# A change to a kernel

A Trainium2 kernel in raw Bass. Each change is traced through the code before it is run; then its result is given, and at the end why.

## The inputs

From the reference program:

~~~python
kernel_name = 'mk_seq_preln_d1_jaxref_r8_b95a69'
~~~

The reference program's inputs, by name, type and shape:

~~~text
L0_attn_x: float32 [4, 512, 128]
L0_attn_ln_g: float32 [128]
L0_attn_ln_b: float32 [128]
L0_attn_W_in: float32 [128, 512]
L0_attn_conv_w: float32 [256, 4]
L0_attn_conv_b: float32 [256]
L0_attn_W_xp: float32 [256, 40]
L0_attn_W_dt: float32 [8, 256]
L0_attn_b_dt: float32 [256]
L0_attn_A_log: float32 [256, 16]
L0_attn_D_param: float32 [256]
L0_attn_W_out: float32 [256, 128]
L0_attn_res_scale: float32 [1]
L0_ffn_t_emb: float32 [4, 128]
L0_ffn_sw1: float32 [128, 256]
L0_ffn_sb1: float32 [256]
L0_ffn_sw3: float32 [128, 256]
L0_ffn_sb3: float32 [256]
L0_ffn_sw2: float32 [256, 128]
L0_ffn_sb2: float32 [128]
L0_ffn_w1: float32 [8, 128, 128]
L0_ffn_b1: float32 [8, 128]
L0_ffn_w2: float32 [8, 128, 128]
L0_ffn_b2: float32 [8, 128]
~~~

## The kernel

This version passes the check below. Parts that the changes do not touch are left out, as marked.

~~~python
import concourse.bass as bass
from concourse import mybir
from contextlib import ExitStack
SEQS, T, D = 4, 512, 128
E, N, R, TAPS = 256, 16, 8, 4
HALF = 2
CH = T // 128
EXPERTS, CLASS = 8, T // 8
HID = 256
VECS = 2 + 5 * HALF + EXPERTS
VECS1 = 2 + 2 * HALF
EPS = 1e-5
KEEP = T + TAPS - 1
STATES = 2
RING = 4
WARM = 16
DECAYS, DRIVES, HCS, CS, BANKS = 8, 4, 3, 2, 4
LEAD = 2
AHEAD = 6
ROW_C, ROW_B, ROW_DT, ROWS, SPLIT = (0, 32, 64), 16, 96, 104, 96
FIRST = {
    "PE": [("warm", 0), ("cols", 0), ("tr1", 0), ("u0a", 0), ("u0b", 0), ("u1a", 0), ("u1b", 0), ("z0", 0), ("z1", 0),
           ("xd", 0), ("tr1_1", 0), ("dt", 0), ("tr1_2", 0), ("tr1_3", 0)],
    "ACT": [("cols", 0), ("xn", 0), ("tr1", 0), ("u0", 0), ("u1", 0), ("z0", 0), ("z1", 0), ("log_exp", 0), ("xd", 0),
            ("soft", 0)],
    "DVE": [("ln1", 0), ("weights", 0), ("cols", 0), ("ln1", 1), ("ln1", 2), ("ln1", 3), ("csel", 0), ("xres", 0),
            ("xn", 1), ("xn", 2), ("xn", 3), ("tr1_1", 0), ("mid", 0), ("tr1_2", 0), ("tr1_3", 0), ("soft", 0)],
    "POOL": [("fac1", 0), ("csel", 0), ("fac1", 1), ("rest", 0), ("low", 0)],
    "SP": [("b_out", 0)],
}
EARLY = {
    "PE": {8: ["cols2"], 9: ["bias"]},
    "DVE": {1: ["xres1"], 2: ["xres2"], 3: ["xres3"], 10: ["cols2"], 11: ["bias"]},
    "ACT": {}, "POOL": {}, "SP": {},
}
PROJ = {
    "PE": {0: ["u0a"], 1: ["u0b"], 2: ["u1a"], 3: ["u1b"], 5: ["z0", "z1"], 6: ["xd"], 7: ["dt"]},
    "ACT": {4: ["u0", "u1"], 6: ["z0", "z1"], 7: ["xd"], 8: ["relu", "exp"], 9: ["ln", "mid"]},
    "DVE": {9: ["cor"]},
    "POOL": {8: ["rest"], 10: ["sum"], 11: ["dt"], 12: ["wdt"], 13: ["low"]},
    "SP": {7: ["b_out"]},
}
FFN = {
    "PE": {0: ["y"], 4: ["wo"], 8: ["tr2"], 10: ["s0", "s1"], 11: ["g0", "g1"], 12: ["eu0", "eu1"], 13: ["fo0"],
# ... lines 45 to 47 left out
    "POOL": {1: ["gate"], 7: ["fac2"], 9: ["x1b"]},
    "SP": {21: ["store"]},
}
LOW_AFTER = next(n for n, steps in PROJ["POOL"].items() if "low" in steps)
OPENS = {"cols": ["cols"], "cols2": ["cols2"], "bias": ["bias"], "tr1": ["tr1"], "u0a": ["u0"], "u1a": ["u1"], "z0": ["z0"], "z1": ["z1"],
         "xd": ["xd"], "dt": ["dt0", "dt1"], "wo": ["wo"], "tr2": ["tr2"], "s0": ["s0"], "s1": ["s1"], "g0": ["g0"],
         "g1": ["g1"], "eu0": ["eu0"], "eu1": ["eu1"], "fo0": ["fo"], "bt": ["bt"]}
def order(engine):
    yield from FIRST[engine]
    for b in range(SEQS):
        for n in range(N):
            yield ("unit", b, n)
            if b == 0:
                yield from ((s, 0) for s in EARLY[engine].get(n, []))
            if b > 1:
                yield from ((s, b - 2) for s in FFN[engine].get(n + N, []))
            if b > 0:
                yield from ((s, b - 1) for s in FFN[engine].get(n, []))
            if b < SEQS - 1:
                yield from ((s, b + 1) for s in PROJ[engine].get(n, []))
    for n in range(2 * N):
        yield from ((s, SEQS - 2) for s in FFN[engine].get(n + N, []))
        yield from ((s, SEQS - 1) for s in FFN[engine].get(n, []))
def bank_uses():
    names = [(name, item[1]) for item in order("PE") if item[0] in OPENS for name in OPENS[item[0]]]
    return {name: u for u, name in enumerate(names)}
def experts_of(j):
    return [(11 * j + 7919 * k) % EXPERTS for k in range(2)]
def classes_of(e):
    return [next(j for j in range(8) if experts_of(j)[k] == e) for k in range(2)]
def build(nc, x, ln_g, ln_b, W_in, conv_w, conv_b, W_xp, W_dt, b_dt, A_log, D_param, W_out, res_scale,
          sw1, sb1, sw3, sb3, sw2, sb2, w1, b1, w2, b2, route, out):
    f32, bf16 = mybir.dt.float32, mybir.dt.bfloat16
    ALU, ACT = mybir.AluOpType, mybir.ActivationFunctionType
    USES = bank_uses()
    b_scratch = nc.dram_tensor("b_scratch", (SEQS, N, T), f32, kind="Internal").ap()
    with ExitStack() as ctx:
        def sb(name, shape, dt=f32):
            return ctx.enter_context(nc.sbuf_tensor(name, shape, dt))
        def ps(name, shape):
            return ctx.enter_context(nc.psum_tensor(name, shape, f32))
        def sem(name):
            return ctx.enter_context(nc.semaphore(name))
        ident = sb("ident", [128, 128])
        sel = sb("sel", [SPLIT, N])
        csel = sb("csel", [SPLIT, N, 128], bf16)
        vec_rows, vec_rows2 = sb("vec_rows", [VECS1, 128]), sb("vec_rows2", [VECS - VECS1, 128])
        cols = sb("cols", [128, VECS])
        g_col, b_col = cols[:, 0:1], cols[:, 1:2]
# ... lines 97 to 100 left out
        xp_in = sb("xp_in", [128, HALF, R + 2 * N])
        w_xp = sb("w_xp", [128, HALF, ROWS])
# ... lines 103 to 115 left out
        xnT = sb("xnT", [128, SEQS, KEEP])
        u2, gz = sb("u2", [128, 2, HALF, T]), sb("gz", [128, 2, HALF, T])
        small = sb("small", [ROWS, 2, T])
        cparts = sb("cparts", [SPLIT, 2, T], bf16)
        crest = sb("crest", [SPLIT, T])
        cmid = sb("cmid", [SPLIT, T], bf16)
        bexp, brelu, bln, bcor = (sb(n, [128, HALF, T]) for n in ("bexp", "brelu", "bln", "bcor"))
        dt, wdt = sb("dt", [128, 2, HALF, T]), sb("wdt", [128, 2, HALF, T])
        bbc = sb("bbc", [128, RING * STATES, T])
        decay = sb("decay", [128, DECAYS, T])
        drive = sb("drive", [128, DRIVES, HALF, T])
        h = sb("h", [128, 2, HALF, T])
        hc = sb("hc", [128, HCS, HALF, T])
        xn = hc[:, 0:2].rearrange("p r h t -> p (r h t)").rearrange("p (b c d) -> p b c d", b=SEQS, c=CH)
        yd, yg = sb("yd", [128, HALF, T]), sb("yg", [128, HALF, T])
        taps = yd[:, :, :].rearrange("p h t -> p (h t)").rearrange("p (e k) -> p e k", k=TAPS)
        w_e2 = yg[:, :, :].rearrange("p h t -> p (h t)").rearrange("p (e c) -> p e c", e=EXPERTS)
        x1, x1b = sb("x1", [128, CH, D]), sb("x1b", [128, CH, D])
        xn2, xT = sb("xn2", [128, CH, D]), sb("xT", [128, T])
        hs1, hs = sb("hs1", [128, HALF, T]), sb("hs", [128, HALF, T])
        he = sb("he", [128, EXPERTS, 2 * CLASS])
        fo = hs1[:, 0]
        res = sb("res", [128, 2, CH, D])
        cbc = [ps(f"cbc{i}", [128, T]) for i in range(CS)]
        yacc = ps("yacc", [128, HALF, T])
        bank = [ps(f"bank{i}", [128, T]) for i in range(BANKS)]
        early = [yacc[:, 0, :], yacc[:, 1, :], cbc[0][:, :]]
        x_in = [sem(f"x_in{b}") for b in range(SEQS)]
        in_vecs, in_vecs2, in_w_in, in_w_mid, in_w_scan, in_w_ffn = (
            sem(n) for n in ("in_vecs", "in_vecs2", "in_w_in", "in_w_mid", "in_w_scan", "in_w_ffn"))
        const_ok, pad_ok, conv_ok, xpz_ok, xpw_ok = (sem(n) for n in ("const_ok", "pad_ok", "conv_ok", "xpz_ok", "xpw_ok"))
        a_ok, aneg_ok, e2h_ok, bias_ok, cols_ok = (sem(n) for n in ("a_ok", "aneg_ok", "e2h_ok", "bias_ok", "cols_ok"))
        cols2_ok, sel_ok, early_ok = (sem(n) for n in ("cols2_ok", "sel_ok", "early_ok"))
        stat1_ok, mv1_ok, fac1_ok, facr_ok, stat2_ok, mv2_ok, fac2_ok = (
            sem(n) for n in ("stat1_ok", "mv1_ok", "fac1_ok", "facr_ok", "stat2_ok", "mv2_ok", "fac2_ok"))
        pool_chain = sem("pool_chain")
        xn_ok, xres_ok, xnT_ok, u2_ok, gz_ok = (sem(n) for n in ("xn_ok", "xres_ok", "xnT_ok", "u2_ok", "gz_ok"))
        small_ok, hi_ok, rest_ok, mid_ok, low_ok = (sem(n) for n in ("small_ok", "hi_ok", "rest_ok", "mid_ok", "low_ok"))
        b_out = sem("b_out")
        bbc_in = [sem(f"bbc_in{i}") for i in range(RING)]
        babs_ok, brelu_ok, bexp_ok, bln_ok = (sem(n) for n in ("babs_ok", "brelu_ok", "bexp_ok", "bln_ok"))
        bcor_ok, bcor2_ok, bsum_ok, dt_ok, wdt_ok = (sem(n) for n in ("bcor_ok", "bcor2_ok", "bsum_ok", "dt_ok", "wdt_ok"))
        filled = sem("filled")
        freed = [sem(f"freed{i}") for i in range(BANKS)]
        decay_ok, drive_ok, scan_ok, hc_ok, cbc_ok, yacc_ok = (
            sem(n) for n in ("decay_ok", "drive_ok", "scan_ok", "hc_ok", "cbc_ok", "yacc_ok"))
        yd_ok, yg_ok, x1_ok, x1b_ok, xn2_ok, xT_ok = (sem(n) for n in ("yd_ok", "yg_ok", "x1_ok", "x1b_ok", "xn2_ok", "xT_ok"))
        hs1_ok, hs_ok, he_ok, fo_ok, res_ok = (sem(n) for n in ("hs1_ok", "hs_ok", "he_ok", "fo_ok", "res_ok"))
        stored = sem("stored")
        def tokens(v):
            return v.rearrange("(i c jj) d -> jj i c d", c=CH, jj=2)
        def softplus_end(eng, on, s, b, hfs=slice(0, HALF)):
            halves, done = hfs.stop - hfs.start, 2 * b + hfs.stop
            if s == "sum":
                eng.wait_ge(bcor2_ok, done)
                eng.wait_ge(brelu_ok, done)
                on.tensor_tensor(out=brelu[:, hfs, :], in0=brelu[:, hfs, :], in1=bcor[:, hfs, :],
                                 op=ALU.add).then_inc(bsum_ok, halves)
            elif s == "dt":
                eng.wait_ge(bln_ok, done)
                eng.wait_ge(bsum_ok, done)
                on.tensor_tensor(out=dt[:, b % 2, hfs], in0=bln[:, hfs, :], in1=brelu[:, hfs, :],
                                 op=ALU.add).then_inc(dt_ok, halves)
            else:
                eng.wait_ge(dt_ok, done)
                if b == 0:
                    eng.wait_ge(u2_ok, 2)
                on.tensor_tensor(out=wdt[:, b % 2, hfs], in0=dt[:, b % 2, hfs], in1=u2[:, b % 2, hfs],
                                 op=ALU.mult).then_inc(wdt_ok, halves)
        def second_part(eng, copy, b):
            eng.wait_ge(rest_ok, b + 1)
            copy(cparts[32:64, b % 2], crest[32:64, :]).then_inc(mid_ok, 1)
            copy(cmid[64:96, :], crest[64:96, :]).then_inc(mid_ok, 1)
        def gate(eng, on, b):
            eng.wait_ge(yd_ok, 2 * (b + 1))
            if b == 0:
                eng.wait_ge(e2h_ok, 1)
            if b >= 1:
                eng.wait_ge(x1_ok, b)
            on.tensor_tensor(out=yg[:, :, :], in0=yd[:, :, :], in1=gz[:, b % 2], op=ALU.mult).then_inc(yg_ok, 1)
        def drives(g):
            return g + 2
        block = ctx.enter_context(nc.Block())
        @block.sync
        def _(sp):
# ... lines 201 to 213 left out
            sp.dma_start(w_out[:, :, :], W_out.rearrange("(h p) d -> p h d", p=128)).then_inc(in_w_ffn, 16)
            sp.dma_start(w_s1[:, :], sw1).then_inc(in_w_ffn, 16)
            sp.dma_start(w_s3[:, :], sw3).then_inc(in_w_ffn, 16)
            sp.dma_start(w_s2[:, :, :], sw2.rearrange("(h p) d -> p h d", p=128)).then_inc(in_w_ffn, 16)
            sp.dma_start(w_e1[:, :, :], w1.rearrange("e c h -> c e h")).then_inc(in_w_ffn, 16)
            sp.dma_start(w_e2, w2.rearrange("e h c -> h e c")).then_inc(in_w_ffn, 16)
            sp.dma_start(rs_col[:, :], res_scale.partition_broadcast(128)).then_inc(in_w_ffn, 16)
            def load_b(g):
                b, n = divmod(g, N)
                if g >= RING * STATES:
                    sp.wait_ge(drive_ok, drives(g + STATES - RING * STATES - 1))
                at = g % (RING * STATES)
                sp.dma_start(bbc[:, at:at + STATES, :].rearrange("p n t -> p (n t)"),
                             b_scratch[b, n:n + STATES, :].rearrange("n t -> (n t)").partition_broadcast(128))\
                  .then_inc(bbc_in[g // STATES % RING], 16)
            for item in order("SP"):
                if item[0] == "unit":
                    g = N * item[1] + item[2] + AHEAD
                    if g % STATES == 0 and g < N * SEQS:
                        load_b(g)
                if item[0] == "b_out":
                    b = item[1]
                    sp.wait_ge(small_ok, b + 1)
                    sp.dma_start(b_scratch[b], small[ROW_B:ROW_B + N, b % 2, :]).then_inc(b_out, 16)
                    sp.wait_ge(b_out, 16 * (b + 1))
                    if b == 0:
                        for g in range(0, AHEAD, STATES):
                            load_b(g)
                if item[0] == "store":
                    b = item[1]
                    sp.wait_ge(res_ok, b + 1)
                    for jj in range(2):
                        sp.dma_start(tokens(out[b])[jj], res[64 * jj:64 * jj + 64, b % 2]).then_inc(stored, 16)
            sp.wait_ge(stored, 32 * SEQS)
        @block.gpsimd
        def _(pool):
            chain, tt = [0], nc.gpsimd.tensor_tensor
            def link(ins):
                chain[0] += 1
                ins.then_inc(pool_chain, 1)
                pool.wait_ge(pool_chain, chain[0])
# ... lines 255 to 265 left out
            def factors(mv, seqs, k):
                f = [tiny[:, k + i, seqs, :] for i in range(8)]
                link(tt(out=f[0], in0=mv[:, seqs, :, 1], in1=k_eps[:, seqs, :], op=ALU.add))
                link(tt(out=f[1], in0=f[0], in1=k_mhalf[:, seqs, :], op=ALU.pow))
                link(tt(out=f[2], in0=mv[:, seqs, :, 0], in1=k_mone[:, seqs, :], op=ALU.mult))
                return f
            def unit(g):
                b, n = divmod(g, N)
                if n == 0:
                    pool.wait_ge(wdt_ok, 2 * (b + 1))
                if g % STATES == 0:
                    pool.wait_ge(bbc_in[g // STATES % RING], 16 * (g // STATES // RING + 1))
                if g >= DRIVES:
                    pool.wait_ge(scan_ok, 2 * (g - DRIVES + 1))
                nc.gpsimd.tensor_tensor(out=drive[:, g % DRIVES], in0=wdt[:, b % 2],
                                        in1=bbc[:, g % (RING * STATES), :].unsqueeze(1).broadcast_to([128, HALF, T]),
                                        op=ALU.mult).then_inc(drive_ok, 1)
            for item in order("POOL"):
                s, b = item[0], item[1]
                if s == "unit":
                    g = N * b + item[2]
                    if g == 0:
                        pool.wait_ge(bbc_in[0], 16)
                        for hf in range(HALF):
                            pool.wait_ge(wdt_ok, hf + 1)
                            nc.gpsimd.tensor_tensor(out=drive[:, 0, hf], in0=wdt[:, 0, hf], in1=bbc[:, 0, :],
                                                    op=ALU.mult).then_inc(drive_ok, 1)
                        for ahead in range(1, LEAD):
                            unit(ahead)
                    if g + LEAD < N * SEQS:
                        unit(g + LEAD)
                elif s == "csel":
                    link(nc.gpsimd.memset(sel[:, :], 0.0))
                    for q in ROW_C:
                        ins = nc.gpsimd.affine_select(out=sel[:, :], in_=sel[:, :], compare_op=ALU.not_equal,
                                                      fill=1.0, base=-q, pattern=[[-1, N]], channel_multiplier=1)
                        if q == ROW_C[-1]:
                            ins.then_inc(sel_ok, 1)
                        else:
                            link(ins)
                elif s == "fac1":
                    seqs = slice(0, 1) if b == 0 else slice(1, SEQS)
                    pool.wait_ge(mv1_ok, CH if b == 0 else CH * SEQS)
                    f = factors(mv1, seqs, 0)
                    link(tt(out=f[3], in0=f[1], in1=f[1], op=ALU.mult))
# ... lines 311 to 313 left out
                    link(tt(out=f[7], in0=f[6], in1=f[1], op=ALU.mult))
                    tt(out=tiny[:, 12, seqs, :], in0=f[7], in1=f[2], op=ALU.mult).then_inc(fac1_ok, 1)
                    tt(out=tiny[:, 13, seqs, :], in0=f[1], in1=k_one[:, seqs, :], op=ALU.add)
                    tt(out=tiny[:, 14, seqs, :], in0=f[1], in1=f[2], op=ALU.mult).then_inc(facr_ok, 1)
                elif s == "rest":
                    pool.wait_ge(hi_ok, b + 1)
                    tt(out=crest[:, :], in0=small[0:SPLIT, b % 2], in1=cparts[:, b % 2],
                       op=ALU.subtract).then_inc(rest_ok, 1)
                elif s == "low":
                    pool.wait_ge(rest_ok, b + 1)
                    if b > 0:
                        pool.wait_ge(drive_ok, drives(N * (b - 1) + LOW_AFTER + LEAD))
                    pool.wait_ge(mid_ok, 2 * (b + 1))
                    tt(out=cparts[64:96, b % 2], in0=crest[64:96, :], in1=cmid[64:96, :],
                       op=ALU.subtract).then_inc(low_ok, 1)
                    pool.wait_ge(low_ok, b + 1)
                elif s in ("sum", "dt", "wdt") and b > 0:
                    softplus_end(pool, nc.gpsimd, s, b)
                elif s == "gate" and b < SEQS - 1:
                    gate(pool, nc.gpsimd, b)
                elif s == "fac2":
                    pool.wait_ge(mv2_ok, CH * (b + 1))
                    f = factors(mv2, slice(b, b + 1), 8)
                    tt(out=f[3], in0=f[1], in1=f[2], op=ALU.mult).then_inc(fac2_ok, 1)
# ... lines 338 to 344 left out
        def _(act):
# ... lines 346 to 350 left out
            def full(step, b):
                u = USES[step, b]
                act.wait_ge(filled, u + 1)
                return bank[u % BANKS], u % BANKS
            def log_exp():
                nc.scalar.preload_act_table_set("natural_log_exp_and_others")
            def decays(g):
                b, n = divmod(g, N)
                for hf in range(HALF):
                    if n == 0:
                        act.wait_ge(dt_ok, 2 * b + hf + 1)
                    r = 2 * g + hf
                    if r >= DECAYS:
                        act.wait_ge(scan_ok, r - DECAYS + 1)
                    fn(decay[:, r % DECAYS, :], dt[:, b % 2, hf, :], ACT.Exp,
                       scale=a_neg[:, hf, n:n + 1]).then_inc(decay_ok, 1)
            for item in order("ACT"):
                s, b = item[0], item[1]
# ... lines 369 to 414 left out
                elif s == "xd":
                    m, k = full(s, b)
                    fn(small[:, b % 2], m[0:ROWS, :], ACT.Identity).then_inc(small_ok, 1)
                    act.wait_ge(small_ok, b + 1)
                    act.sem_inc(freed[k], 1)
                    fn(cparts[:, b % 2], small[0:SPLIT, b % 2], ACT.Identity).then_inc(hi_ok, 1)
                elif s == "mid":
                    second_part(act, nc.scalar.copy, b)
                elif s in ("soft", "relu", "exp", "ln"):
                    for hfs in ([slice(0, 1), slice(1, 2)] if b == 0 else [slice(0, HALF)]):
                        halves, done = hfs.stop - hfs.start, 2 * b + hfs.stop
# ... lines 426 to 474 left out
        def _(pe):
            mm = nc.tensor.matmul
            def take(step, b):
                u = USES[step, b]
                if u >= BANKS:
                    pe.wait_ge(freed[u % BANKS], u // BANKS)
                return bank[u % BANKS]
            def accumulate(g):
                b, n = divmod(g, N)
                pe.wait_ge(hc_ok, g + 1)
                if n == 0 and b >= 1:
                    pe.wait_ge(yd_ok, 2 * b)
                for hf in range(HALF):
                    ins = mm(yacc[:, hf, :], ident[:, :], hc[:, g % HCS, hf], start=(n == 0), stop=(n == N - 1))
                ins.then_inc(yacc_ok, 1)
            def broadcast(g):
                b, n = divmod(g, N)
                if n == 0:
                    pe.wait_ge(low_ok, b + 1)
                    pe.wait_ge(mid_ok, 2 * (b + 1))
                if g >= CS:
                    pe.wait_ge(hc_ok, g - CS + 1)
                mm(cbc[g % CS][:, :], csel[:, n, :], cparts[:, b % 2], start=True, stop=True).then_inc(cbc_ok, 1)
            for item in order("PE"):
                s, b = item[0], item[1]
                if s == "unit":
                    n = item[2]
                    g = N * b + n
                    if g == 0:
                        pe.wait_ge(const_ok, 2)
                        pe.wait_ge(xnT_ok, SEQS)
                        broadcast(0)
                    if g + 1 < N * SEQS:
                        broadcast(g + 1)
                    if n >= 1:
                        accumulate(g - 1)
                elif s == "warm":
                    pe.wait_ge(const_ok, 1)
                    for i in range(WARM):
                        mm(cbc[1][:, 0:128], ident[:, :], ident[:, :], start=True, stop=True)
                elif s == "cols":
                    pe.wait_ge(in_vecs, 16 * 4)
                    nc.tensor.transpose(take(s, b)[:, 0:VECS1], vec_rows[:, :], ident[0:VECS1, 0:VECS1]).then_inc(filled, 1)
                elif s == "cols2":
                    pe.wait_ge(in_vecs2, 16 * 4)
                    rows = VECS - VECS1
                    nc.tensor.transpose(take(s, b)[:, 0:rows], vec_rows2[:, :], ident[0:rows, 0:rows]).then_inc(filled, 1)
# ... lines 522 to 554 left out
                elif s in ("z0", "z1"):
                    m = take(s, b)
                    hf = int(s[1])
                    mm(m[:, :], w_in[:, E + hf * 128:E + (hf + 1) * 128], xnT[:, b, TAPS - 1:],
                       start=True, stop=True).then_inc(filled, 1)
                elif s == "xd":
                    m = take(s, b)
                    if b == 0:
                        pe.wait_ge(xpw_ok, 9 + 1)
                    pe.wait_ge(u2_ok, 2 * (b + 1))
                    for hf in range(HALF):
                        ins = mm(m[0:ROWS, :], w_xp[:, hf, :], u2[:, b % 2, hf], start=(hf == 0), stop=(hf == 1))
                    ins.then_inc(filled, 1)
                elif s == "dt":
                    pe.wait_ge(small_ok, b + 1)
                    for hf in range(HALF):
                        m = take(f"dt{hf}", b)
# ... lines 572 to 626 left out
        def _(dve):
            v = nc.vector
            def full(step, b):
                u = USES[step, b]
                dve.wait_ge(filled, u + 1)
                return bank[u % BANKS], u % BANKS
            def stats(src, stat, mv, stat_ok, mv_ok, b):
                for c in range(CH):
                    v.bn_stats(out=stat[:, b, c, :], in_=src[:, c, :]).then_inc(stat_ok, 1)
                for c in range(CH):
                    dve.wait_ge(stat_ok, CH * b + c + 1)
                    v.bn_aggr(out=mv[:, b, c, :], in_=stat[:, b, c, :]).then_inc(mv_ok, 1)
            def correction(b, hfs=slice(0, HALF)):
                halves, done = hfs.stop - hfs.start, 2 * b + hfs.stop
                dve.wait_ge(bexp_ok, done)
                v.tensor_scalar(bcor[:, hfs, :], bexp[:, hfs, :], 1.0, 1.0, ALU.add, ALU.subtract).then_inc(bcor_ok, halves)
                dve.wait_ge(bcor_ok, done)
                v.tensor_tensor(out=bcor[:, hfs, :], in0=bexp[:, hfs, :], in1=bcor[:, hfs, :],
                                op=ALU.subtract).then_inc(bcor2_ok, halves)
            v.memset(w_xp[:, :, :], 0.0).then_inc(xpz_ok, 1)
            for item in order("DVE"):
                s, b = item[0], item[1]
                if s == "unit":
                    n = item[2]
                    g = N * b + n
                    if g > 0:
                        dve.wait_ge(drive_ok, drives(g))
                    for hf in range(HALF):
                        r = 2 * g + hf
                        dve.wait_ge(decay_ok, r + 1)
                        if g == 0:
                            dve.wait_ge(drive_ok, hf + 1)
                        v.tensor_tensor_scan(h[:, g % 2, hf, :], decay[:, r % DECAYS, :], drive[:, g % DRIVES, hf], 0.0,
                                             ALU.mult, ALU.add).then_inc(scan_ok, 1)
                    dve.wait_ge(scan_ok, 2 * g + 2)
                    dve.wait_ge(cbc_ok, g + 1)
                    if g == 0:
                        dve.wait_ge(early_ok, SEQS - 1)
                    if g >= HCS:
                        dve.wait_ge(yacc_ok, g - HCS + 1)
                    v.tensor_tensor(out=hc[:, g % HCS], in0=h[:, g % 2],
                                    in1=cbc[g % CS][:, :].unsqueeze(1).broadcast_to([128, HALF, T]),
                                    op=ALU.mult).then_inc(hc_ok, 1)
                elif s == "ln1":
                    dve.wait_ge(x_in[b], 32)
                    stats(xin[:, b], stat1, mv1, stat1_ok, mv1_ok, b)
                elif s == "weights":
                    dve.wait_ge(in_w_in, 32)
                    for k in range(TAPS):
                        ins = v.tensor_tensor(out=w_conv[:, k, :], in0=w_in[:, 0:E], in1=taps[:, :, k], op=ALU.mult)
                    ins.then_inc(conv_ok, 1)
                    dve.wait_ge(in_w_mid, 32)
                    dve.wait_ge(xpz_ok, 1)
                    for hf in range(HALF):
                        for q in ROW_C:
                            v.tensor_copy(w_xp[:, hf, q:q + N], xp_in[:, hf, R + N:R + 2 * N]).then_inc(xpw_ok, 1)
                        v.tensor_copy(w_xp[:, hf, ROW_B:ROW_B + N], xp_in[:, hf, R:R + N]).then_inc(xpw_ok, 1)
                        v.tensor_copy(w_xp[:, hf, ROW_DT:ROWS], xp_in[:, hf, 0:R]).then_inc(xpw_ok, 1)
                    dve.wait_ge(a_ok, 1)
                    v.tensor_scalar(a_neg[:, :, :], a_exp[:, :, :], -1.0, None, ALU.mult).then_inc(aneg_ok, 1)
                elif s == "cols":
                    m, k = full(s, b)
                    v.tensor_copy(cols[:, 0:VECS1], m[:, 0:VECS1]).then_inc(cols_ok, 1)
                    dve.wait_ge(cols_ok, 1)
                    dve.sem_inc(freed[k], 1)
                elif s == "cols2":
                    m, k = full(s, b)
                    v.tensor_copy(cols[:, VECS1:VECS], m[:, 0:VECS - VECS1]).then_inc(cols2_ok, 1)
                    dve.wait_ge(cols2_ok, 1)
                    dve.sem_inc(freed[k], 1)
                elif s == "csel":
                    dve.wait_ge(sel_ok, 1)
                    v.tensor_copy(csel[:, :, :], sel[:, :].unsqueeze(2).broadcast_to([SPLIT, N, 128])).then_inc(const_ok, 1)
                elif s == "xn":
                    dve.wait_ge(fac1_ok, 2)
                    for c in range(CH):
# ... lines 703 to 705 left out
                elif s in ("tr1_1", "tr1_2", "tr1_3"):
                    q = int(s[4:])
                    dve.wait_ge(early_ok, q)
                    v.tensor_scalar(xnT[:, q, TAPS - 1:].rearrange("p (i j) -> p j i", j=8),
                                    early[q - 1].rearrange("p (j i) -> p j i", j=8), g_col, b_col,
                                    ALU.mult, ALU.add).then_inc(xnT_ok, 1)
                elif s == "mid":
                    second_part(dve, v.tensor_copy, b)
                elif s in ("xres", "xres1", "xres2", "xres3"):
                    q = int(s[4:] or 0)
                    dve.wait_ge(facr_ok, min(q, 1) + 1)
# ... lines 717 to 784 left out
_INS = ['L0_attn_x', 'L0_attn_ln_g', 'L0_attn_ln_b', 'L0_attn_W_in', 'L0_attn_conv_w', 'L0_attn_conv_b',
# ... lines 786 to 788 left out
def kernel(**inputs):
# ... lines 790 to 795 left out
    for name in _INS:
        a = _np.ascontiguousarray(inputs[name])
        arrays[f"in_{name}_dram"] = a
        args.append(nc.dram_tensor(f"in_{name}_dram", a.shape, _mybir.dt.from_np(a.dtype), kind="ExternalInput").ap())
    route = _np.zeros((EXPERTS + 1, CH, 128), _np.float32)
    for j in range(8):
        at = slice(64 * (j % 2), 64 * (j % 2) + 64)
# ... lines 803 to 806 left out
    args.append(nc.dram_tensor("route_dram", route.shape, _mybir.dt.float32, kind="ExternalInput").ap())
    args.append(nc.dram_tensor("out_0_dram", (SEQS, T, D), _mybir.dt.float32, kind="ExternalOutput").ap())
# ... lines 809 to 812 left out
~~~

## The check

Each version is built for the chip and then run in the instruction-level simulator with its race detector on. The run must end, and the outputs must be finite and agree with the reference within bounds. A version can fail by a data race, a semaphore race, a deadlock, NaN or inf, wrong values, a read of memory that it has not written, or a refusal by the build. The simulator fills memory that was never written with NaN and refuses most reads of bytes that still belong to an earlier tile.

## Change 1, to the kernel above

~~~diff
--- before.py
+++ after.py
@@ -14,19 +14,19 @@
 STATES = 2
 RING = 4
 WARM = 16
-DECAYS, DRIVES, HCS, CS, BANKS = 8, 4, 3, 2, 4
+DECAYS, DRIVES, HCS, BANKS = 8, 4, 3, 4
 LEAD = 2
 AHEAD = 6
-ROW_C, ROW_B, ROW_DT, ROWS, SPLIT = (0, 32, 64), 16, 96, 104, 96
+ROW_DT, ROWS = 2 * N, 2 * N + R
 FIRST = {
     "PE": [("warm", 0), ("cols", 0), ("tr1", 0), ("u0a", 0), ("u0b", 0), ("u1a", 0), ("u1b", 0), ("z0", 0), ("z1", 0),
            ("xd", 0), ("tr1_1", 0), ("dt", 0), ("tr1_2", 0), ("tr1_3", 0)],
     "ACT": [("cols", 0), ("xn", 0), ("tr1", 0), ("u0", 0), ("u1", 0), ("z0", 0), ("z1", 0), ("log_exp", 0), ("xd", 0),
             ("soft", 0)],
-    "DVE": [("ln1", 0), ("weights", 0), ("cols", 0), ("ln1", 1), ("ln1", 2), ("ln1", 3), ("csel", 0), ("xres", 0),
-            ("xn", 1), ("xn", 2), ("xn", 3), ("tr1_1", 0), ("mid", 0), ("tr1_2", 0), ("tr1_3", 0), ("soft", 0)],
-    "POOL": [("fac1", 0), ("csel", 0), ("fac1", 1), ("rest", 0), ("low", 0)],
-    "SP": [("b_out", 0)],
+    "DVE": [("ln1", 0), ("weights", 0), ("cols", 0), ("ln1", 1), ("ln1", 2), ("ln1", 3), ("xres", 0),
+            ("xn", 1), ("xn", 2), ("xn", 3), ("tr1_1", 0), ("tr1_2", 0), ("tr1_3", 0), ("soft", 0)],
+    "POOL": [("fac1", 0), ("fac1", 1)],
+    "SP": [("bc_out", 0)],
 }
 EARLY = {
     "PE": {8: ["cols2"], 9: ["bias"]},
@@ -35,10 +35,10 @@
 }
 PROJ = {
     "PE": {0: ["u0a"], 1: ["u0b"], 2: ["u1a"], 3: ["u1b"], 5: ["z0", "z1"], 6: ["xd"], 7: ["dt"]},
-    "ACT": {4: ["u0", "u1"], 6: ["z0", "z1"], 7: ["xd"], 8: ["relu", "exp"], 9: ["ln", "mid"]},
+    "ACT": {4: ["u0", "u1"], 6: ["z0", "z1"], 7: ["xd"], 8: ["relu", "exp"], 9: ["ln"]},
     "DVE": {9: ["cor"]},
-    "POOL": {8: ["rest"], 10: ["sum"], 11: ["dt"], 12: ["wdt"], 13: ["low"]},
-    "SP": {7: ["b_out"]},
+    "POOL": {10: ["sum"], 11: ["dt"], 12: ["wdt"]},
+    "SP": {7: ["bc_out"]},
 }
 FFN = {
     "PE": {0: ["y"], 4: ["wo"], 8: ["tr2"], 10: ["s0", "s1"], 11: ["g0", "g1"], 12: ["eu0", "eu1"], 13: ["fo0"],
@@ -48,7 +48,6 @@
     "POOL": {1: ["gate"], 7: ["fac2"], 9: ["x1b"]},
     "SP": {21: ["store"]},
 }
-LOW_AFTER = next(n for n, steps in PROJ["POOL"].items() if "low" in steps)
 OPENS = {"cols": ["cols"], "cols2": ["cols2"], "bias": ["bias"], "tr1": ["tr1"], "u0a": ["u0"], "u1a": ["u1"], "z0": ["z0"], "z1": ["z1"],
          "xd": ["xd"], "dt": ["dt0", "dt1"], "wo": ["wo"], "tr2": ["tr2"], "s0": ["s0"], "s1": ["s1"], "g0": ["g0"],
          "g1": ["g1"], "eu0": ["eu0"], "eu1": ["eu1"], "fo0": ["fo"], "bt": ["bt"]}
@@ -80,7 +79,7 @@
     f32, bf16 = mybir.dt.float32, mybir.dt.bfloat16
     ALU, ACT = mybir.AluOpType, mybir.ActivationFunctionType
     USES = bank_uses()
-    b_scratch = nc.dram_tensor("b_scratch", (SEQS, N, T), f32, kind="Internal").ap()
+    bc_scratch = nc.dram_tensor("bc_scratch", (SEQS, N, 2, T), f32, kind="Internal").ap()
     with ExitStack() as ctx:
         def sb(name, shape, dt=f32):
             return ctx.enter_context(nc.sbuf_tensor(name, shape, dt))
@@ -89,8 +88,6 @@
         def sem(name):
             return ctx.enter_context(nc.semaphore(name))
         ident = sb("ident", [128, 128])
-        sel = sb("sel", [SPLIT, N])
-        csel = sb("csel", [SPLIT, N, 128], bf16)
         vec_rows, vec_rows2 = sb("vec_rows", [VECS1, 128]), sb("vec_rows2", [VECS - VECS1, 128])
         cols = sb("cols", [128, VECS])
         g_col, b_col = cols[:, 0:1], cols[:, 1:2]
@@ -116,13 +113,10 @@
         xnT = sb("xnT", [128, SEQS, KEEP])
         u2, gz = sb("u2", [128, 2, HALF, T]), sb("gz", [128, 2, HALF, T])
         small = sb("small", [ROWS, 2, T])
-        cparts = sb("cparts", [SPLIT, 2, T], bf16)
-        crest = sb("crest", [SPLIT, T])
-        cmid = sb("cmid", [SPLIT, T], bf16)
         bexp, brelu, bln, bcor = (sb(n, [128, HALF, T]) for n in ("bexp", "brelu", "bln", "bcor"))
         dt, wdt = sb("dt", [128, 2, HALF, T]), sb("wdt", [128, 2, HALF, T])
-        bbc = sb("bbc", [128, RING * STATES, T])
-        decay = sb("decay", [128, DECAYS, T])
+        bcbc = sb("bcbc", [128, RING * STATES, 2, T])
+        decay_sb = sb("decay_sb", [128, DECAYS - 2, T])
         drive = sb("drive", [128, DRIVES, HALF, T])
         h = sb("h", [128, 2, HALF, T])
         hc = sb("hc", [128, HCS, HALF, T])
@@ -132,33 +126,33 @@
         w_e2 = yg[:, :, :].rearrange("p h t -> p (h t)").rearrange("p (e c) -> p e c", e=EXPERTS)
         x1, x1b = sb("x1", [128, CH, D]), sb("x1b", [128, CH, D])
         xn2, xT = sb("xn2", [128, CH, D]), sb("xT", [128, T])
-        hs1, hs = sb("hs1", [128, HALF, T]), sb("hs", [128, HALF, T])
+        hs1, hs = sb("hs1", [128, HALF, T]), yd
         he = sb("he", [128, EXPERTS, 2 * CLASS])
         fo = hs1[:, 0]
         res = sb("res", [128, 2, CH, D])
-        cbc = [ps(f"cbc{i}", [128, T]) for i in range(CS)]
+        decay_ps = [ps(f"decay{i}", [128, T]) for i in range(2)]
+        decay = [decay_sb[:, i, :] for i in range(DECAYS - 2)] + [bk[:, :] for bk in decay_ps]
         yacc = ps("yacc", [128, HALF, T])
         bank = [ps(f"bank{i}", [128, T]) for i in range(BANKS)]
-        early = [yacc[:, 0, :], yacc[:, 1, :], cbc[0][:, :]]
+        early = [yacc[:, 0, :], yacc[:, 1, :], bank[3][:, :]]
         x_in = [sem(f"x_in{b}") for b in range(SEQS)]
         in_vecs, in_vecs2, in_w_in, in_w_mid, in_w_scan, in_w_ffn = (
             sem(n) for n in ("in_vecs", "in_vecs2", "in_w_in", "in_w_mid", "in_w_scan", "in_w_ffn"))
-        const_ok, pad_ok, conv_ok, xpz_ok, xpw_ok = (sem(n) for n in ("const_ok", "pad_ok", "conv_ok", "xpz_ok", "xpw_ok"))
+        const_ok, pad_ok, conv_ok, xpw_ok = (sem(n) for n in ("const_ok", "pad_ok", "conv_ok", "xpw_ok"))
         a_ok, aneg_ok, e2h_ok, bias_ok, cols_ok = (sem(n) for n in ("a_ok", "aneg_ok", "e2h_ok", "bias_ok", "cols_ok"))
-        cols2_ok, sel_ok, early_ok = (sem(n) for n in ("cols2_ok", "sel_ok", "early_ok"))
+        cols2_ok, early_ok, warm_ok = (sem(n) for n in ("cols2_ok", "early_ok", "warm_ok"))
         stat1_ok, mv1_ok, fac1_ok, facr_ok, stat2_ok, mv2_ok, fac2_ok = (
             sem(n) for n in ("stat1_ok", "mv1_ok", "fac1_ok", "facr_ok", "stat2_ok", "mv2_ok", "fac2_ok"))
         pool_chain = sem("pool_chain")
         xn_ok, xres_ok, xnT_ok, u2_ok, gz_ok = (sem(n) for n in ("xn_ok", "xres_ok", "xnT_ok", "u2_ok", "gz_ok"))
-        small_ok, hi_ok, rest_ok, mid_ok, low_ok = (sem(n) for n in ("small_ok", "hi_ok", "rest_ok", "mid_ok", "low_ok"))
-        b_out = sem("b_out")
-        bbc_in = [sem(f"bbc_in{i}") for i in range(RING)]
+        small_ok, bc_out = sem("small_ok"), sem("bc_out")
+        bcbc_in = [sem(f"bcbc_in{i}") for i in range(RING)]
         babs_ok, brelu_ok, bexp_ok, bln_ok = (sem(n) for n in ("babs_ok", "brelu_ok", "bexp_ok", "bln_ok"))
         bcor_ok, bcor2_ok, bsum_ok, dt_ok, wdt_ok = (sem(n) for n in ("bcor_ok", "bcor2_ok", "bsum_ok", "dt_ok", "wdt_ok"))
         filled = sem("filled")
         freed = [sem(f"freed{i}") for i in range(BANKS)]
-        decay_ok, drive_ok, scan_ok, hc_ok, cbc_ok, yacc_ok = (
-            sem(n) for n in ("decay_ok", "drive_ok", "scan_ok", "hc_ok", "cbc_ok", "yacc_ok"))
+        decay_ok, drive_ok, scan_ok, hc_ok, yacc_ok = (
+            sem(n) for n in ("decay_ok", "drive_ok", "scan_ok", "hc_ok", "yacc_ok"))
         yd_ok, yg_ok, x1_ok, x1b_ok, xn2_ok, xT_ok = (sem(n) for n in ("yd_ok", "yg_ok", "x1_ok", "x1b_ok", "xn2_ok", "xT_ok"))
         hs1_ok, hs_ok, he_ok, fo_ok, res_ok = (sem(n) for n in ("hs1_ok", "hs_ok", "he_ok", "fo_ok", "res_ok"))
         stored = sem("stored")
@@ -182,10 +176,6 @@
                     eng.wait_ge(u2_ok, 2)
                 on.tensor_tensor(out=wdt[:, b % 2, hfs], in0=dt[:, b % 2, hfs], in1=u2[:, b % 2, hfs],
                                  op=ALU.mult).then_inc(wdt_ok, halves)
-        def second_part(eng, copy, b):
-            eng.wait_ge(rest_ok, b + 1)
-            copy(cparts[32:64, b % 2], crest[32:64, :]).then_inc(mid_ok, 1)
-            copy(cmid[64:96, :], crest[64:96, :]).then_inc(mid_ok, 1)
         def gate(eng, on, b):
             eng.wait_ge(yd_ok, 2 * (b + 1))
             if b == 0:
@@ -218,27 +208,28 @@
             sp.dma_start(w_e1[:, :, :], w1.rearrange("e c h -> c e h")).then_inc(in_w_ffn, 16)
             sp.dma_start(w_e2, w2.rearrange("e h c -> h e c")).then_inc(in_w_ffn, 16)
             sp.dma_start(rs_col[:, :], res_scale.partition_broadcast(128)).then_inc(in_w_ffn, 16)
-            def load_b(g):
+            def load_bc(g):
                 b, n = divmod(g, N)
                 if g >= RING * STATES:
                     sp.wait_ge(drive_ok, drives(g + STATES - RING * STATES - 1))
+                    sp.wait_ge(hc_ok, g + STATES - RING * STATES)
                 at = g % (RING * STATES)
-                sp.dma_start(bbc[:, at:at + STATES, :].rearrange("p n t -> p (n t)"),
-                             b_scratch[b, n:n + STATES, :].rearrange("n t -> (n t)").partition_broadcast(128))\
-                  .then_inc(bbc_in[g // STATES % RING], 16)
+                sp.dma_start(bcbc[:, at:at + STATES].rearrange("p n k t -> p (n k t)"),
+                             bc_scratch[b, n:n + STATES].rearrange("n k t -> (n k t)").partition_broadcast(128))\
+                  .then_inc(bcbc_in[g // STATES % RING], 16)
             for item in order("SP"):
                 if item[0] == "unit":
                     g = N * item[1] + item[2] + AHEAD
                     if g % STATES == 0 and g < N * SEQS:
-                        load_b(g)
-                if item[0] == "b_out":
+                        load_bc(g)
+                if item[0] == "bc_out":
                     b = item[1]
                     sp.wait_ge(small_ok, b + 1)
-                    sp.dma_start(b_scratch[b], small[ROW_B:ROW_B + N, b % 2, :]).then_inc(b_out, 16)
-                    sp.wait_ge(b_out, 16 * (b + 1))
+                    sp.dma_start(bc_scratch[b].rearrange("n k t -> (n k) t"), small[0:ROW_DT, b % 2, :]).then_inc(bc_out, 16)
+                    sp.wait_ge(bc_out, 16 * (b + 1))
                     if b == 0:
                         for g in range(0, AHEAD, STATES):
-                            load_b(g)
+                            load_bc(g)
                 if item[0] == "store":
                     b = item[1]
                     sp.wait_ge(res_ok, b + 1)
@@ -274,35 +265,26 @@
                 if n == 0:
                     pool.wait_ge(wdt_ok, 2 * (b + 1))
                 if g % STATES == 0:
-                    pool.wait_ge(bbc_in[g // STATES % RING], 16 * (g // STATES // RING + 1))
+                    pool.wait_ge(bcbc_in[g // STATES % RING], 16 * (g // STATES // RING + 1))
                 if g >= DRIVES:
                     pool.wait_ge(scan_ok, 2 * (g - DRIVES + 1))
                 nc.gpsimd.tensor_tensor(out=drive[:, g % DRIVES], in0=wdt[:, b % 2],
-                                        in1=bbc[:, g % (RING * STATES), :].unsqueeze(1).broadcast_to([128, HALF, T]),
+                                        in1=bcbc[:, g % (RING * STATES), 0, :].unsqueeze(1).broadcast_to([128, HALF, T]),
                                         op=ALU.mult).then_inc(drive_ok, 1)
             for item in order("POOL"):
                 s, b = item[0], item[1]
                 if s == "unit":
                     g = N * b + item[2]
                     if g == 0:
-                        pool.wait_ge(bbc_in[0], 16)
+                        pool.wait_ge(bcbc_in[0], 16)
                         for hf in range(HALF):
                             pool.wait_ge(wdt_ok, hf + 1)
-                            nc.gpsimd.tensor_tensor(out=drive[:, 0, hf], in0=wdt[:, 0, hf], in1=bbc[:, 0, :],
+                            nc.gpsimd.tensor_tensor(out=drive[:, 0, hf], in0=wdt[:, 0, hf], in1=bcbc[:, 0, 0, :],
                                                     op=ALU.mult).then_inc(drive_ok, 1)
                         for ahead in range(1, LEAD):
                             unit(ahead)
                     if g + LEAD < N * SEQS:
                         unit(g + LEAD)
-                elif s == "csel":
-                    link(nc.gpsimd.memset(sel[:, :], 0.0))
-                    for q in ROW_C:
-                        ins = nc.gpsimd.affine_select(out=sel[:, :], in_=sel[:, :], compare_op=ALU.not_equal,
-                                                      fill=1.0, base=-q, pattern=[[-1, N]], channel_multiplier=1)
-                        if q == ROW_C[-1]:
-                            ins.then_inc(sel_ok, 1)
-                        else:
-                            link(ins)
                 elif s == "fac1":
                     seqs = slice(0, 1) if b == 0 else slice(1, SEQS)
                     pool.wait_ge(mv1_ok, CH if b == 0 else CH * SEQS)
@@ -315,18 +297,6 @@
                     tt(out=tiny[:, 12, seqs, :], in0=f[7], in1=f[2], op=ALU.mult).then_inc(fac1_ok, 1)
                     tt(out=tiny[:, 13, seqs, :], in0=f[1], in1=k_one[:, seqs, :], op=ALU.add)
                     tt(out=tiny[:, 14, seqs, :], in0=f[1], in1=f[2], op=ALU.mult).then_inc(facr_ok, 1)
-                elif s == "rest":
-                    pool.wait_ge(hi_ok, b + 1)
-                    tt(out=crest[:, :], in0=small[0:SPLIT, b % 2], in1=cparts[:, b % 2],
-                       op=ALU.subtract).then_inc(rest_ok, 1)
-                elif s == "low":
-                    pool.wait_ge(rest_ok, b + 1)
-                    if b > 0:
-                        pool.wait_ge(drive_ok, drives(N * (b - 1) + LOW_AFTER + LEAD))
-                    pool.wait_ge(mid_ok, 2 * (b + 1))
-                    tt(out=cparts[64:96, b % 2], in0=crest[64:96, :], in1=cmid[64:96, :],
-                       op=ALU.subtract).then_inc(low_ok, 1)
-                    pool.wait_ge(low_ok, b + 1)
                 elif s in ("sum", "dt", "wdt") and b > 0:
                     softplus_end(pool, nc.gpsimd, s, b)
                 elif s == "gate" and b < SEQS - 1:
@@ -357,12 +327,14 @@
             def decays(g):
                 b, n = divmod(g, N)
                 for hf in range(HALF):
+                    r = 2 * g + hf
                     if n == 0:
                         act.wait_ge(dt_ok, 2 * b + hf + 1)
-                    r = 2 * g + hf
+                    if r == DECAYS - 2:
+                        act.wait_ge(warm_ok, 1)
                     if r >= DECAYS:
                         act.wait_ge(scan_ok, r - DECAYS + 1)
-                    fn(decay[:, r % DECAYS, :], dt[:, b % 2, hf, :], ACT.Exp,
+                    fn(decay[r % DECAYS], dt[:, b % 2, hf, :], ACT.Exp,
                        scale=a_neg[:, hf, n:n + 1]).then_inc(decay_ok, 1)
             for item in order("ACT"):
                 s, b = item[0], item[1]
@@ -417,9 +389,6 @@
                     fn(small[:, b % 2], m[0:ROWS, :], ACT.Identity).then_inc(small_ok, 1)
                     act.wait_ge(small_ok, b + 1)
                     act.sem_inc(freed[k], 1)
-                    fn(cparts[:, b % 2], small[0:SPLIT, b % 2], ACT.Identity).then_inc(hi_ok, 1)
-                elif s == "mid":
-                    second_part(act, nc.scalar.copy, b)
                 elif s in ("soft", "relu", "exp", "ln"):
                     for hfs in ([slice(0, 1), slice(1, 2)] if b == 0 else [slice(0, HALF)]):
                         halves, done = hfs.stop - hfs.start, 2 * b + hfs.stop
@@ -487,31 +456,20 @@
                 for hf in range(HALF):
                     ins = mm(yacc[:, hf, :], ident[:, :], hc[:, g % HCS, hf], start=(n == 0), stop=(n == N - 1))
                 ins.then_inc(yacc_ok, 1)
-            def broadcast(g):
-                b, n = divmod(g, N)
-                if n == 0:
-                    pe.wait_ge(low_ok, b + 1)
-                    pe.wait_ge(mid_ok, 2 * (b + 1))
-                if g >= CS:
-                    pe.wait_ge(hc_ok, g - CS + 1)
-                mm(cbc[g % CS][:, :], csel[:, n, :], cparts[:, b % 2], start=True, stop=True).then_inc(cbc_ok, 1)
             for item in order("PE"):
                 s, b = item[0], item[1]
                 if s == "unit":
                     n = item[2]
                     g = N * b + n
                     if g == 0:
-                        pe.wait_ge(const_ok, 2)
                         pe.wait_ge(xnT_ok, SEQS)
-                        broadcast(0)
-                    if g + 1 < N * SEQS:
-                        broadcast(g + 1)
                     if n >= 1:
                         accumulate(g - 1)
                 elif s == "warm":
                     pe.wait_ge(const_ok, 1)
                     for i in range(WARM):
-                        mm(cbc[1][:, 0:128], ident[:, :], ident[:, :], start=True, stop=True)
+                        ins = mm(decay_ps[0][:, 0:128], ident[:, :], ident[:, :], start=True, stop=True)
+                    ins.then_inc(warm_ok, 1)
                 elif s == "cols":
                     pe.wait_ge(in_vecs, 16 * 4)
                     nc.tensor.transpose(take(s, b)[:, 0:VECS1], vec_rows[:, :], ident[0:VECS1, 0:VECS1]).then_inc(filled, 1)
@@ -560,7 +518,7 @@
                 elif s == "xd":
                     m = take(s, b)
                     if b == 0:
-                        pe.wait_ge(xpw_ok, 9 + 1)
+                        pe.wait_ge(xpw_ok, 3 * HALF)
                     pe.wait_ge(u2_ok, 2 * (b + 1))
                     for hf in range(HALF):
                         ins = mm(m[0:ROWS, :], w_xp[:, hf, :], u2[:, b % 2, hf], start=(hf == 0), stop=(hf == 1))
@@ -643,7 +601,6 @@
                 dve.wait_ge(bcor_ok, done)
                 v.tensor_tensor(out=bcor[:, hfs, :], in0=bexp[:, hfs, :], in1=bcor[:, hfs, :],
                                 op=ALU.subtract).then_inc(bcor2_ok, halves)
-            v.memset(w_xp[:, :, :], 0.0).then_inc(xpz_ok, 1)
             for item in order("DVE"):
                 s, b = item[0], item[1]
                 if s == "unit":
@@ -656,16 +613,17 @@
                         dve.wait_ge(decay_ok, r + 1)
                         if g == 0:
                             dve.wait_ge(drive_ok, hf + 1)
-                        v.tensor_tensor_scan(h[:, g % 2, hf, :], decay[:, r % DECAYS, :], drive[:, g % DRIVES, hf], 0.0,
+                        v.tensor_tensor_scan(h[:, g % 2, hf, :], decay[r % DECAYS], drive[:, g % DRIVES, hf], 0.0,
                                              ALU.mult, ALU.add).then_inc(scan_ok, 1)
                     dve.wait_ge(scan_ok, 2 * g + 2)
-                    dve.wait_ge(cbc_ok, g + 1)
+                    if g % STATES == 0:
+                        dve.wait_ge(bcbc_in[g // STATES % RING], 16 * (g // STATES // RING + 1))
                     if g == 0:
                         dve.wait_ge(early_ok, SEQS - 1)
                     if g >= HCS:
                         dve.wait_ge(yacc_ok, g - HCS + 1)
                     v.tensor_tensor(out=hc[:, g % HCS], in0=h[:, g % 2],
-                                    in1=cbc[g % CS][:, :].unsqueeze(1).broadcast_to([128, HALF, T]),
+                                    in1=bcbc[:, g % (RING * STATES), 1, :].unsqueeze(1).broadcast_to([128, HALF, T]),
                                     op=ALU.mult).then_inc(hc_ok, 1)
                 elif s == "ln1":
                     dve.wait_ge(x_in[b], 32)
@@ -676,11 +634,10 @@
                         ins = v.tensor_tensor(out=w_conv[:, k, :], in0=w_in[:, 0:E], in1=taps[:, :, k], op=ALU.mult)
                     ins.then_inc(conv_ok, 1)
                     dve.wait_ge(in_w_mid, 32)
-                    dve.wait_ge(xpz_ok, 1)
                     for hf in range(HALF):
-                        for q in ROW_C:
-                            v.tensor_copy(w_xp[:, hf, q:q + N], xp_in[:, hf, R + N:R + 2 * N]).then_inc(xpw_ok, 1)
-                        v.tensor_copy(w_xp[:, hf, ROW_B:ROW_B + N], xp_in[:, hf, R:R + N]).then_inc(xpw_ok, 1)
+                        rows = w_xp[:, hf, 0:ROW_DT].rearrange("p (n k) -> p n k", k=2)
+                        v.tensor_copy(rows[:, :, 0], xp_in[:, hf, R:R + N]).then_inc(xpw_ok, 1)
+                        v.tensor_copy(rows[:, :, 1], xp_in[:, hf, R + N:R + 2 * N]).then_inc(xpw_ok, 1)
                         v.tensor_copy(w_xp[:, hf, ROW_DT:ROWS], xp_in[:, hf, 0:R]).then_inc(xpw_ok, 1)
                     dve.wait_ge(a_ok, 1)
                     v.tensor_scalar(a_neg[:, :, :], a_exp[:, :, :], -1.0, None, ALU.mult).then_inc(aneg_ok, 1)
@@ -694,9 +651,6 @@
                     v.tensor_copy(cols[:, VECS1:VECS], m[:, 0:VECS - VECS1]).then_inc(cols2_ok, 1)
                     dve.wait_ge(cols2_ok, 1)
                     dve.sem_inc(freed[k], 1)
-                elif s == "csel":
-                    dve.wait_ge(sel_ok, 1)
-                    v.tensor_copy(csel[:, :, :], sel[:, :].unsqueeze(2).broadcast_to([SPLIT, N, 128])).then_inc(const_ok, 1)
                 elif s == "xn":
                     dve.wait_ge(fac1_ok, 2)
                     for c in range(CH):
@@ -709,8 +663,6 @@
                     v.tensor_scalar(xnT[:, q, TAPS - 1:].rearrange("p (i j) -> p j i", j=8),
                                     early[q - 1].rearrange("p (j i) -> p j i", j=8), g_col, b_col,
                                     ALU.mult, ALU.add).then_inc(xnT_ok, 1)
-                elif s == "mid":
-                    second_part(dve, v.tensor_copy, b)
                 elif s in ("xres", "xres1", "xres2", "xres3"):
                     q = int(s[4:] or 0)
                     dve.wait_ge(facr_ok, min(q, 1) + 1)
~~~

### Trace

1. The diff, in order.
 - Constants: `CS`, `ROW_C`, `ROW_B` and `SPLIT` go; `ROW_DT, ROWS` become 32, 40.
 - Order tables: `csel`, `mid`, `rest` and `low` go; `b_out` becomes `bc_out`. `LOW_AFTER` goes.
 - DRAM scratch becomes (SEQS, N, 2, T).
 - SBUF: `sel`, `csel`, `cparts`, `crest`, `cmid` go; `bbc` becomes `bcbc` [128, 8, 2, 512]; `decay` becomes six SBUF slots plus two PSUM banks; `hs` becomes `yd`.
 - PSUM: `cbc` goes, `decay_ps` comes; `early[2]` moves from `cbc[0]` to `bank[3]`.
 - Semaphores: `xpz_ok`, `sel_ok`, `hi_ok`, `rest_ok`, `mid_ok`, `low_ok`, `cbc_ok` go; `warm_ok` and `bcbc_in` come.
 - SP: `load_bc` adds a wait on `hc_ok`; the scratch store covers rows 0 to 31.
 - POOL: drives read `bcbc[..., 0, :]`.
 - ACT: `decays` waits on `warm_ok` at r = 6; `hi_ok` and `mid` work go.
 - PE: `broadcast` goes; warm-up writes `decay_ps[0]`; `xd` waits `xpw_ok` 6.
 - DVE: memset of `w_xp` goes; scan reads the new `decay` list; `hc` multiplies by `bcbc[..., 1, :]`; `w_xp` rows interleave.

2. Row layout. `w_xp` columns 0, 2, ..., 30 get B, columns 1, 3, ..., 31 get C, and 32 to 39 get dt. All 40 are written, so the removed memset leaves no hole. Increments are 3 per half, 6 in all, matching `3 * HALF`. `small` rows 2n+k land in `bc_scratch[b]` as (n k), so `bcbc[..., 0, :]` is B and `[..., 1, :]` is C. The dt matmul's operands are partly left out; rows 32 to 39 start on a quadrant, which is legal.

3. SBUF. `bcbc` adds 16 KiB per partition. Removed: `csel` 4, `cparts` 2, `crest` 2, `cmid` 1, two decay slots 4, `hs` 4 KiB, 17 KiB in all. The total does not grow. PSUM: `decay_ps` 2, `yacc` 2, `bank` 4, eight banks exactly.

4. Ring of `bcbc`. Can a reload overwrite C still being read? For g = 8, slot 0: `drive_ok` at least `drives(1)` = 3, and `hc_ok` at least 8 + 2 - 8 = 2, so units 0 and 1 have finished both reads. For g = 62: `hc_ok` at least 56, covering units 54 and 55. DVE waits for `bcbc_in[g // 2 % 4]` at 16, 32, ... on even g, and the next increment to that semaphore needs `hc_ok` from after that wait, so counts do not mix. No cycle: at unit m SP loads m + 6 and needs only hc up to unit m - 1. The ring closes.

5. PSUM decay. r = 6 writes `decay_ps[0]`, which warm-up wrote; `warm_ok` sits on the last warm matmul, and the Trainium skill states that matmuls complete in program order. r = 14 waits `scan_ok` 7, i.e. scan r = 6 complete. The scan takes one PSUM and one SBUF tensor, within VectorE's limit of one PSUM tensor input. For ACT writing and DVE reading, the waits `decay_ok` and `scan_ok` alternate on each bank. It holds.

6. `hs` on `yd`. A sequence's `yd` is read by `gate` before its FFN, and the `taps` view was consumed in `weights`. The FFN writers and readers of `hs` are left out, so this stays unsettled and carries no weight.

7. `early[2]` = `bank[3]`. Who owns bank 3 when `tr1_3` writes it? Numbering by `bank_uses` over PE's list: `cols` 0, `tr1` 1, `u0` 2, `u1` 3, `z0` 4, `z1` 5, `xd` 6, then `dt` opens `dt0` 7 and `dt1` 8. `tr1_1`, `tr1_2` and `tr1_3` are not in `OPENS`, so they take no number. Bank = u % 4, hence `u1` and `dt0` (7 % 4 = 3) both live in bank 3.

8. PE's order ends `xd, tr1_1, dt, tr1_2, tr1_3`. So PE fills bank 3 with `dt0`, then bank 0 with `dt1`, then transposes sequence 3 into bank 3. `take("dt0", 0)` waits `freed[3]` at least 1, which is the release of `u1`. `dt1` waits `freed[0]` at least 2, the release of `cols` and `z0`. Neither shows that `dt0` was consumed; its release would make `freed[3]` 2.

9. Does anything else order the consumer of `dt0` before `tr1_3`? ACT's `soft` follows `xd` and handles the softplus on dt. DVE's `soft` comes after its `tr1_3`, which waits `early_ok` 3, so DVE cannot have finished its share first. The input of `tr1_3`, `xn` for sequence 3, is written by DVE's `xn` steps, listed before DVE's `tr1_1`; these precede and do not depend on the dt softplus. Nothing on this path follows the `dt0` read.

10. Could the early transposes themselves wait on `freed[3]`? The PE body of `tr1_q` is among the left-out lines, and the diff has no hunk there, so it is as written when `early[2]` was `cbc[0]`, a bank outside the `freed` scheme. Such a wait had no purpose then. The printed waits therefore leave the reads of `dt0` unordered with the transpose writing bank 3. Both touch the same bank and partitions; the Trainium skill also warns that a TensorE write against another engine's access of one bank and quadrant raises a collision.

11. The other side: could the next user of bank 3 overwrite `early[2]`? After `dt1`, sequence 1 takes u0 = 9, u1 = 10 and z0 = 11, with `cols2` and `bias` only at n = 8, 9. `z0` of sequence 1 is bank 3, at n = 5, behind `pe.wait_ge(xnT_ok, SEQS)` in unit 0, which counts DVE's read of `early[2]`. That side is ordered.

12. Weighing. The ring, the PSUM decay slots and the row layout close. The fault is the reuse of bank 3: `tr1_3` follows `dt0` into the same bank with no wait for its reader. If the transpose wins, dt for half 0 also becomes wrong, but the unordered accesses are what the race detector meets first. The forecast is a data race on PSUM bank 3, with the unseen `tr1_q` body as the remaining doubt.

Verdict before the run: it fails with a data race (chance of passing: 13 in 100).

### Result

The version failed with a data race.

~~~text
PsumBankConflict: PSUM bank conflict (core 0): Activation READ(bank3) and the earlier PE WRITE(bank3) both use PSUM bank 7, partitions 0-31, and nothing orders them: the earlier instruction is PE instruction #47 and engine Activation is only synchronized with PE instructions through #38.
Prior Instruction I-1098 :  PE Matmult out=[dt.float32@bank3_set+384:[[512, 128], [1, 128]]] in=[dt.float32@ident_set:[[128, 128], [1, 128]], dt.float32@hc_set+1920:[[3072, 128], [1, 128]]] start_tensor_calc=True stop_tensor_calc=True is_transpose=True tile_size=(128, 128) tile_position=(0, 0)  update:S[early_ok]++1
Current Instruction I-515 : ACT Activation wait:S[filled]>=8 out=[dt.float32@bexp_set:[[1024, 128], [1, 512]]] in=[dt.float32@bank3_set:[[512, 128], [1, 512]], dt.float32@cols_set+4:[[20, 128], [1, 1]], 1, 0] func=ActivationFunctionType.Abs  update:S[babs_ok]++1
~~~

## Trying a fix

Steps 8 and 9 found this: PE #47, the `tr1_3` transpose, writes `bank3` (PSUM bank 7) unordered with ACT's `filled` >= 8 read of `dt0`, use 7. The third early target needs an idle bank: `decay_ps[1]`, with r = 7 waiting for `xnT_ok`.

~~~diff
--- before.py
+++ after.py
@@ -135,5 +135,5 @@
         yacc = ps("yacc", [128, HALF, T])
         bank = [ps(f"bank{i}", [128, T]) for i in range(BANKS)]
-        early = [yacc[:, 0, :], yacc[:, 1, :], bank[3][:, :]]
+        early = [yacc[:, 0, :], yacc[:, 1, :], decay_ps[1][:, :]]
         x_in = [sem(f"x_in{b}") for b in range(SEQS)]
         in_vecs, in_vecs2, in_w_in, in_w_mid, in_w_scan, in_w_ffn = (
@@ -333,4 +333,6 @@
                     if r == DECAYS - 2:
                         act.wait_ge(warm_ok, 1)
+                    if r == DECAYS - 1:
+                        act.wait_ge(xnT_ok, SEQS)
                     if r >= DECAYS:
                         act.wait_ge(scan_ok, r - DECAYS + 1)
~~~

Warm-up writes only `decay_ps[0]`, so `decay_ps[1]` is idle until r = 7. The wait for `xnT_ok` at `SEQS` puts that write after DVE's read of `early[2]`, hence after the transpose. No cycle should arise: the printed order places `tr1_3` ahead of the units, independent of `decays`. No PSUM is added. The main doubt is a fault hidden so far, above all `hs` sharing `yd`, whose FFN readers are left out. Chance of passing: 79 in 100.

The patched version passed the check.

The run confirms the repair as a whole: the reported pair is gone and no other fault shows; it was not run on a chip. It cures the fault. Neither hunk was tested alone. "needs an idle bank" is too strong: ordering `tr1_3` after the release of `dt0` would also order the pair, provided that nothing before that release waits for `tr1_3`; the lines of that release are left out. The new wait holds r = 7 until `xnT` of all four sequences is written. PE's `tr1_q` body, ACT's `tr1` body and ACT's unit body are left out too, so for the count of `xnT_ok` and the absence of a cycle the try rests on the run.

## Why change 1 failed

A scratch tile in a rotated bank must itself be ordered against the rotation's uses, because `take` asks only for the release of the use before. `tr1_3` is not in `OPENS`, so it gets no such wait. Before the change `early[2]` was `cbc[0]`, outside the rotation, and `broadcast(0)` came after `pe.wait_ge(xnT_ok, SEQS)`.

A chip is exposed too: by the code, ACT can read transposed `xn` as dt.

The trace in hindsight. The forecast was right, by the real cause. Steps 7 and 8 decided it, and the message bears out the pair that they name. Step 10 rested on the left-out `tr1_q` body, and step 9 on the partly left-out `xn` and `soft` bodies; the message settles both doubts for this pair. Step 6 left `hs` on `yd` open. The patched version keeps that line and passes, which settles it for the simulator only.

To carry over. When a scratch PSUM tile is moved onto a bank that a rotation hands out, number the rotation's uses and check that the new write is ordered, directly or through a chain of waits, after the readers of the bank's use before it, and that the bank's next writer is ordered after the scratch tile's readers.
